# One RWKV layer: time-mix recurrence and channel-mix with layer norms

A Trainium2 kernel in raw Bass, and a series of changes to it. Each change is traced through the code, then its result is given.

The kernel runs one RWKV layer in float32 over groups of `GB` = 4 batch rows, each of 128 tokens by 512 channels. The sync engine loads the constants once, and loads and stores per group. The tensor engine fills three rotating PSUM banks, four `vb` banks and `y_ps`, the scalar engine evaluates functions and drains banks, the vector engine does norms, mixes and the scan, and GpSimd adds the mixes and multiplies the states by the receptance. Each engine runs its own program with its own loop over groups, and counted semaphores order them: `at(g, count, n)` gives the target `g * count + n`. Within a group, `claim` lets a bank be refilled only after the use three places earlier has been drained.

## The inputs

The reference program's inputs, by name, type and shape:

~~~text
x: float32 [64, 128, 512]
ctx_2048: float32 [64, 128, 512]
L0_xattn_ln1_w: float32 [512]
L0_xattn_ln1_b: float32 [512]
L0_xattn_ln2_w: float32 [512]
L0_xattn_ln2_b: float32 [512]
L0_xattn_maa_x: float32 [512]
L0_xattn_maa_w: float32 [512]
L0_xattn_maa_k: float32 [512]
L0_xattn_maa_v: float32 [512]
L0_xattn_maa_r: float32 [512]
L0_xattn_maa_g: float32 [512]
L0_xattn_maa_w1: float32 [512, 160]
L0_xattn_maa_w2: float32 [5, 32, 512]
L0_xattn_time_decay: float32 [512]
L0_xattn_decay_w1: float32 [512, 64]
L0_xattn_decay_w2: float32 [64, 512]
L0_xattn_faaaa: float32 [32, 16, 1]
L0_xattn_Wr: float32 [512, 512]
L0_xattn_Wk: float32 [512, 512]
L0_xattn_Wv: float32 [512, 512]
L0_xattn_Wg: float32 [512, 512]
L0_xattn_Wo: float32 [512, 512]
L0_xattn_gn_w: float32 [512]
L0_xattn_gn_b: float32 [512]
L0_xattn_fmaa_k: float32 [512]
L0_xattn_fmaa_r: float32 [512]
L0_xattn_fWk: float32 [512, 512]
L0_xattn_fWr: float32 [512, 512]
L0_xattn_fWv: float32 [512, 512]
~~~

## The kernel

This version passes the check below.

~~~python
from contextlib import ExitStack
import concourse.bass as bass
from concourse import mybir
F32 = mybir.dt.float32
ALU = mybir.AluOpType
ACT = mybir.ActivationFunctionType
P = 128
GB = 4
T = GB * P
CT = 4
C = CT * P
S = 16
HT = P // S
DM, DD = 32, 64
EPS = 1e-5
NF = 5
BANKS = 3
STEPS = CT * S
RING = 4
VECS = ["ln1_w", "ln1_b", "ln2_w", "ln2_b", "maa_x", "maa_w", "maa_k", "maa_v", "maa_r", "maa_g",
        "time_decay", "faaaa", "gn_w", "gn_b", "fmaa_k", "fmaa_r"]
MATS = ["Wr", "Wk", "Wv", "Wg", "Wo", "fWk", "fWr", "fWv"]
SELS = ["ident", "spread", "gather", "headsum", "center", "headmean"]
SELW = {"ident": P, "spread": 4 * P, "gather": 4 * 32, "headsum": P, "center": P, "headmean": P}
def general_uses():
    uses = [("state", "act")] + [(f"tr1_{c}", "act") for c in range(CT)] + [("lora0", "act"), ("lora1", "act")]
    def mix(f):
        return [(f"mix{f}_{c}", "dve") for c in range(CT)]
    def proj(f):
        return [(f"proj{f}_{c}", "act") for c in range(CT)]
    uses += mix(0) + mix(1) + [("decay_in", "act")] + proj(0) + mix(2) + proj(1) + mix(3) + proj(2)
    uses += mix(4) + proj(3) + proj(4)
    for c in range(CT):
        uses += [(f"bonus_{c}", "dve"), (f"center_{c}", "dve"), (f"var_{c}", "act")]
    uses += [(f"wo_{b}", "dve") for b in range(GB)] + [(f"tr2_{c}", "act") for c in range(CT)]
    uses += [(f"key_{c}", "act") for c in range(CT)]
    for b in range(GB):
        uses += [(f"recept_{b}", "act"), (f"value_{b}", "dve")]
    return uses
def rwkv_kernel(nc, x, ctx_in, vecs, mats, maa_w1, maa_w2, decay_w1, decay_w2, sels, out):
    NB = x.shape[0]
    NG = NB // GB
    uses = general_uses()
    order = {name: n for n, (name, _) in enumerate(uses)}
    who = dict(uses)
    rank = {name: sum(w == who[name] for _, w in uses[:n]) for name, n in order.items()}
    per = {w: sum(u[1] == w for u in uses) for w in ("act", "dve")}
    with ExitStack() as ctx:
        def sb(name, shape):
            return ctx.enter_context(nc.sbuf_tensor(name, shape, F32))
        def sem(name):
            return ctx.enter_context(nc.semaphore(name))
        vec = sb("vec", [P, len(VECS), CT])
        mat = {n: sb("m_" + n, [P, CT, C]) for n in MATS}
        w1 = sb("w1", [P, CT, NF * DM])
        w2a = sb("w2a", [4 * DM, C])
        w2b = sb("w2b", [DM, C])
        dw1 = sb("dw1", [P, CT, DD])
        dw2 = sb("dw2", [DD, C])
        sel = {n: sb("s_" + n, [P, SELW[n]]) for n in SELS}
        eps = sb("eps", [P, 1])
        spare = sb("spare", [P, 1])
        x_in = sb("x_in", [P, GB, C])
        x_res = sb("x_res", [P, GB, C])
        st_rows = sb("st_rows", [P, C])
        st_cols = sb("st_cols", [P, CT, 2, GB])
        s0 = sb("s0", [P, GB, CT, S])
        stats = sb("stats", [P, GB, 6])
        mv = sb("mv", [P, GB, 2])
        lnv = sb("lnv", [P, GB])
        rstd = sb("rstd", [P, GB])
        xa = sb("xa", [P, CT, GB, P + 1])
        sx = sb("sx", [P, CT, T])
        xz = [sb(f"xz{i}", [P, CT, T]) for i in range(2)]
        th0 = sb("th0", [4 * DM, T])
        th1 = sb("th1", [DM, T])
        dl = sb("dl", [DD, T])
        ew = sb("ew", [P, 2, T])
        w_sh = sb("w_sh", [P, CT, GB, P])
        k_pad = sb("k_pad", [P, CT, GB, P + 1])
        v_pad = sb("v_pad", [P, CT, GB, P + 1])
        r_sb = sb("r_sb", [P, CT, GB, P])
        g_sb = sb("g_sb", [P, CT, T])
        xn = g_sb[:, :, :]
        states = sb("states", [P, RING, GB, P])
        mixt = states[:, :, :, :].rearrange("p r b l -> p r (b l)")
        rr = mixt
        prods = sb("prods", [P, RING, T])
        rkf = sb("rkf", [P, GB, P])
        bon = sb("bon", [P, GB, P])
        y_sb = sb("y_sb", [P, T])
        ysq = sb("ysq", [P, T])
        lnr = ew[:, 0, :]
        rs = sb("rs", [P, T])
        z_sb = ysq
        yg = xz[1]
        x1 = x_res
        relu = ew
        kk = sx
        xk2, xr2 = xz
        bank = [ctx.enter_context(nc.psum_tensor(f"gen{i}", [P, T], F32)) for i in range(BANKS)]
        vb = [ctx.enter_context(nc.psum_tensor(f"vb{i}", [P, GB, P], F32)) for i in range(RING)]
        y_ps = ctx.enter_context(nc.psum_tensor("y_ps", [P, T], F32))
        const_in, x_landed, st_landed, s0_landed, res_landed, stored = (
            sem(n) for n in ("const_in", "x_landed", "st_landed", "s0_landed", "res_landed", "stored"))
        vec_in = sem("vec_in")
        preset = sem("preset")
        filled = sem("filled")
        act_drained = sem("act_drained")
        dve_drained = sem("dve_drained")
        stat = sem("stat")
        lnv_done = sem("lnv_done")
        rstd_done = sem("rstd_done")
        normed = sem("normed")
        shifted = sem("shifted")
        mixed_x = sem("mixed_x")
        mixed = sem("mixed")
        edge = sem("edge")
        decay_ready = sem("decay_ready")
        bcast, s0_put, kv, scanned, prodded, summed = (
            sem(n) for n in ("bcast", "s0_put", "kv", "scanned", "prodded", "summed"))
        bonus_in = sem("bonus_in")
        y_done = sem("y_done")
        squared = sem("squared")
        rs_ready = sem("rs_ready")
        yg_ready = sem("yg_ready")
        shifted2 = sem("shifted2")
        mixed2 = sem("mixed2")
        key_ready = sem("key_ready")
        gated = sem("gated")
        block = ctx.enter_context(nc.Block())
        def v_(name, c):
            return vec[:, VECS.index(name), c:c + 1]
        def at(g, count, n):
            return g * count + n
        def reuse(g, count, n, depth):
            return g * count + max(n + 1 - depth, 0)
        def fill_value(g, name):
            return at(g, len(uses), order[name] + 1)
        def wait_drained(eng, g, name):
            s, w = (act_drained, "act") if who[name] == "act" else (dve_drained, "dve")
            eng.wait_ge(s, at(g, per[w], rank[name] + 1))
        def gbank(name):
            return bank[order[name] % BANKS]
        shifted_view = [xa[:, c, :, 0:P] for c in range(CT)]
        token_view = [xa[:, c, :, 1:P + 1] for c in range(CT)]
        def b3(ap):
            return ap.rearrange("p (b l) -> p b l", b=GB)
        @block.sync
        def _(sp):
            n_const = [0]
            def const(dst, src):
                sp.dma_start(dst, src).then_inc(const_in, 16)
                n_const[0] += 1
            def load(g, first=False):
                if first:
                    sp.wait_ge(preset, 5)
                sp.dma_start(x_in[:, :, :], x[bass.ds(g * GB, GB)].rearrange("b l c -> l b c")).then_inc(x_landed, 16)
                for j in range(2):
                    sp.dma_start(st_rows[j * GB:(j + 1) * GB, :],
                                 ctx_in[bass.ds(g * GB, GB), j, :]).then_inc(st_landed, 16)
            def load_late(g):
                sp.wait_ge(s0_put, at(g, STEPS, 0))
                for b in range(GB):
                    sp.dma_start(s0[:, b, :, :], ctx_in[bass.ds(g * GB + b, 1), 2:2 + S, :].rearrange(
                        "b (ct hp) (hl s t) -> (b hp hl s) ct t", ct=CT, hl=2, t=S)).then_inc(s0_landed, 16)
                sp.wait_ge(stored, at(g, 16 * GB, 0))
                sp.dma_start(x_res[:, :, :], x[bass.ds(g * GB, GB)].rearrange("b l c -> l b c")).then_inc(res_landed, 16)
            def store(g):
                for b in range(GB):
                    sp.wait_ge(gated, at(g, GB, b + 1))
                    sp.dma_start(out[bass.ds(g * GB + b, 1)].rearrange("b l c -> (b l) c"),
                                 x1[:, b, :]).then_inc(stored, 16)
            load(0, True)
            const(sel["ident"][:, :], sels["ident"])
            sp.dma_start(vec[:, :, :], vecs).then_inc(vec_in, 16)
            const(w1[:, :, :], maa_w1)
            const(w2a[:, :], maa_w2[0:4 * DM, :])
            const(w2b[:, :], maa_w2[4 * DM:5 * DM, :])
            const(dw1[:, :, :], decay_w1)
            const(dw2[:, :], decay_w2)
            for n in SELS[1:]:
                const(sel[n][:, :], sels[n])
            for n in MATS:
                const(mat[n][:, :, :], mats[n])
            load_late(0)
            def after(g, last):
                if not last:
                    sp.wait_ge(normed, at(g, 2 * GB, GB))
                    wait_drained(sp, g, "state")
                    load(g + 1)
                store(g)
                if not last:
                    load_late(g + 1)
            with sp.Fori(0, NG - 1) as g:
                after(g, False)
            after(NG - 1, True)
            sp.wait_ge(stored, 16 * GB * NG)
        @block.tensor
        def _(pe):
            N_CONST = 6 + len(SELS) - 1 + len(MATS)
            pe.wait_ge(const_in, 16 * N_CONST)
            def claim(g, name):
                n = order[name]
                if n >= BANKS:
                    wait_drained(pe, g, uses[n - BANKS][0])
            def product(name, pairs, rows=P):
                dst = gbank(name)[0:rows, :]
                for n, (lhsT, rhs) in enumerate(pairs):
                    ins = pe.matmul(dst, lhsT, rhs, start=(n == 0), stop=(n == len(pairs) - 1))
                ins.then_inc(filled, 1)
            def turn(g, name, srcs):
                claim(g, name)
                for n, src in enumerate(srcs):
                    ins = pe.transpose(gbank(name)[:, n * P:(n + 1) * P], src, sel["ident"][:, :])
                ins.then_inc(filled, 1)
            def mix(g, f):
                for c in range(CT):
                    claim(g, f"mix{f}_{c}")
                    cs = slice(c * P, (c + 1) * P)
                    if f < 4:
                        q = slice(DM * f, DM * (f + 1))
                        product(f"mix{f}_{c}", [(w2a[q, cs], th0[q, :])])
                    else:
                        product(f"mix{f}_{c}", [(w2b[:, cs], th1[:, :])])
            def proj(g, f, name):
                src = xz[f % 2]
                for c in range(CT):
                    claim(g, f"proj{f}_{c}")
                    if c == 0:
                        pe.wait_ge(mixed, at(g, NF * CT, CT * (f + 1)))
                    product(f"proj{f}_{c}", [(mat[name][:, k, c * P:(c + 1) * P], src[:, k, :]) for k in range(CT)])
            def scan_bcast(g, m):
                c, i, q = m // S, m % S // 4, m % 4
                if m % S == 0:
                    wait_drained(pe, g, f"proj2_{c}")
                pe.wait_ge(scanned, reuse(g, STEPS, m, RING))
                pe.matmul(vb[q][:, :, :], sel["spread"][32 * q:32 * q + 32, i * P:(i + 1) * P],
                          v_pad[32 * q:32 * q + 32, c, :, 0:P], start=True, stop=True).then_inc(bcast, 1)
            def scan_sum(g, m):
                c, i, q = m // S, m % S // 4, m % 4
                if m % S == 0:
                    pe.wait_ge(y_done, at(g, CT, c))
                pe.wait_ge(prodded, at(g, STEPS, m + 1))
                pe.matmul(y_ps[32 * q:32 * q + 32, :], sel["gather"][:, 32 * i:32 * i + 32],
                          prods[:, m % RING, :], start=(i == 0), stop=(i == 3)).then_inc(summed, 1)
            def group(g):
                pe.wait_ge(act_drained, at(g, per["act"], 0))
                pe.wait_ge(dve_drained, at(g, per["dve"], 0))
                pe.wait_ge(st_landed, at(g, 32, 32))
                turn(g, "state", [st_rows[:, c * P:(c + 1) * P] for c in range(CT)])
                pe.wait_ge(normed, at(g, 2 * GB, GB))
                for c in range(CT):
                    turn(g, f"tr1_{c}", [xn[:, b, c * P:(c + 1) * P] for b in range(GB)])
                pe.wait_ge(mixed_x, at(g, CT, CT))
                claim(g, "lora0")
                product("lora0", [(w1[:, k, 0:P], xz[0][:, k, :]) for k in range(CT)])
                claim(g, "lora1")
                product("lora1", [(w1[:, k, P:P + DM], xz[0][:, k, :]) for k in range(CT)], DM)
                wait_drained(pe, g, "lora1")
                mix(g, 0)
                mix(g, 1)
                claim(g, "decay_in")
                pe.wait_ge(mixed, at(g, NF * CT, CT))
                product("decay_in", [(dw1[:, k, :], xz[0][:, k, :]) for k in range(CT)], DD)
                wait_drained(pe, g, "decay_in")
                for c in range(CT):
                    claim(g, f"proj0_{c}")
                    product(f"proj0_{c}", [(dw2[:, c * P:(c + 1) * P], dl[:, :])])
                mix(g, 2)
                proj(g, 1, "Wk")
                mix(g, 3)
                proj(g, 2, "Wv")
                mix(g, 4)
                proj(g, 3, "Wr")
                proj(g, 4, "Wg")
                for c in range(CT):
                    claim(g, f"bonus_{c}")
                    pe.wait_ge(bonus_in, at(g, CT, c + 1))
                    product(f"bonus_{c}", [(sel["headsum"][:, :], rkf[:, :, :])])
                    for j in range(S + RING - 1):
                        if j < S:
                            scan_bcast(g, c * S + j)
                        if j >= RING - 1:
                            scan_sum(g, c * S + j - RING + 1)
                    claim(g, f"center_{c}")
                    pe.wait_ge(y_done, at(g, CT, c + 1))
                    product(f"center_{c}", [(sel["center"][:, :], y_sb[:, :])])
                    claim(g, f"var_{c}")
                    pe.wait_ge(squared, at(g, CT, c + 1))
                    product(f"var_{c}", [(sel["headmean"][:, :], ysq[:, :])])
                pe.wait_ge(yg_ready, at(g, CT, CT))
                for b in range(GB):
                    claim(g, f"wo_{b}")
                    product(f"wo_{b}", [(yg[:, k, b * P:(b + 1) * P], mat["Wo"][:, k, :]) for k in range(CT)])
                pe.wait_ge(normed, at(g, 2 * GB, 2 * GB))
                for c in range(CT):
                    turn(g, f"tr2_{c}", [xn[:, b, c * P:(c + 1) * P] for b in range(GB)])
                pe.wait_ge(mixed2, at(g, 2 * CT, 2 * CT))
                for c in range(CT):
                    claim(g, f"key_{c}")
                    product(f"key_{c}", [(mat["fWk"][:, k, c * P:(c + 1) * P], xk2[:, k, :]) for k in range(CT)])
                for b in range(GB):
                    claim(g, f"recept_{b}")
                    product(f"recept_{b}", [(xr2[:, k, b * P:(b + 1) * P], mat["fWr"][:, k, :]) for k in range(CT)])
                    if b == 0:
                        pe.wait_ge(key_ready, at(g, CT, CT))
                    claim(g, f"value_{b}")
                    product(f"value_{b}", [(kk[:, k, b * P:(b + 1) * P], mat["fWv"][:, k, :]) for k in range(CT)])
            with pe.Fori(0, NG) as g:
                group(g)
        @block.scalar
        def _(act):
            act.wait_ge(vec_in, 16)
            act.wait_ge(preset, 5)
            def full(g, name):
                act.wait_ge(filled, fill_value(g, name))
            def layernorm_rstd(g, n):
                act.wait_ge(stat, at(g, 4 * GB, 2 * GB * (n + 1)))
                act.activation(lnv[:, :], mv[:, :, 1], ACT.Ln, bias=eps[:, :]).then_inc(lnv_done, 1)
                act.wait_ge(lnv_done, at(g, 2, n + 1))
                act.activation(rstd[:, :], lnv[:, :], ACT.Exp, scale=-0.5).then_inc(rstd_done, 1)
            def channel_major(g, n, w, b, c):
                full(g, f"tr{n}_{c}")
                act.activation(token_view[c], b3(gbank(f"tr{n}_{c}")[:, :]), ACT.Identity, bias=v_(b, c),
                               scale=v_(w, c)).then_inc(act_drained, 1)
            def group(g):
                full(g, "state")
                act.activation(st_cols[:, :, :, :].rearrange("p c j b -> p c (j b)"),
                               gbank("state")[:, :].rearrange("p (c n) -> p c n", c=CT)[:, :, 0:2 * GB], ACT.Copy).then_inc(act_drained, 1)
                wait_drained(act, g, "state")
                act.wait_ge(shifted2, at(g, CT, 0))
                act.wait_ge(mixed2, at(g, 2 * CT, 0))
                act.activation(xa[:, :, :, 0], st_cols[:, :, 1, :], ACT.Copy).then_inc(edge, 1)
                layernorm_rstd(g, 0)
                for c in range(CT):
                    channel_major(g, 1, "ln1_w", "ln1_b", c)
                full(g, "lora0")
                act.activation(th0[:, :], gbank("lora0")[:, :], ACT.Tanh).then_inc(act_drained, 1)
                full(g, "lora1")
                act.activation(th1[:, :], gbank("lora1")[0:DM, :], ACT.Tanh).then_inc(act_drained, 1)
                full(g, "decay_in")
                act.activation(dl[:, :], gbank("decay_in")[0:DD, :], ACT.Tanh).then_inc(act_drained, 1)
                for c in range(CT):
                    name = f"proj0_{c}"
                    full(g, name)
                    act.wait_ge(decay_ready, at(g, CT, c - 1) if c > 1 else at(g, CT, 0))
                    act.activation(ew[:, c % 2, :], gbank(name)[:, :], ACT.Exp,
                                   bias=v_("time_decay", c)).then_inc(act_drained, 1)
                    wait_drained(act, g, name)
                    act.activation(w_sh[:, c, :, 1:P], b3(ew[:, c % 2, :])[:, :, 0:P - 1], ACT.Exp,
                                   scale=-1.0).then_inc(decay_ready, 1)
                for f, dst in ((1, k_pad), (2, v_pad)):
                    for c in range(CT):
                        full(g, f"proj{f}_{c}")
                        act.activation(dst[:, c, :, 1:P + 1], b3(gbank(f"proj{f}_{c}")[:, :]),
                                       ACT.Copy).then_inc(act_drained, 1)
                for c in range(CT):
                    full(g, f"proj3_{c}")
                    act.activation(r_sb[:, c, :, :], b3(gbank(f"proj3_{c}")[:, :]), ACT.Copy).then_inc(act_drained, 1)
                for c in range(CT):
                    full(g, f"proj4_{c}")
                    act.activation(g_sb[:, c, :], gbank(f"proj4_{c}")[:, :], ACT.Silu).then_inc(act_drained, 1)
                act.wait_ge(s0_landed, at(g, 16 * GB, 16 * GB))
                for c in range(CT):
                    for j in range(S):
                        m, i, q = c * S + j, j // 4, j % 4
                        act.wait_ge(bcast, at(g, STEPS, m + 1))
                        act.activation(vb[q][:, :, 0], s0[:, :, c, 4 * q + i], ACT.Copy).then_inc(s0_put, 1)
                    full(g, f"center_{c}")
                    act.activation(ysq[:, :], gbank(f"center_{c}")[:, :], ACT.Square).then_inc(squared, 1)
                    full(g, f"var_{c}")
                    act.activation(lnr, gbank(f"var_{c}")[:, :], ACT.Ln, bias=eps[:, :]).then_inc(act_drained, 1)
                    wait_drained(act, g, f"var_{c}")
                    act.activation(rs[:, :], lnr, ACT.Exp, scale=-0.5).then_inc(rs_ready, 1)
                act.activation(xa[:, :, :, 0], st_cols[:, :, 0, :], ACT.Copy).then_inc(edge, 1)
                layernorm_rstd(g, 1)
                for c in range(CT):
                    channel_major(g, 2, "ln2_w", "ln2_b", c)
                for c in range(CT):
                    full(g, f"key_{c}")
                    act.wait_ge(key_ready, at(g, CT, c - 1) if c > 1 else at(g, CT, 0))
                    act.activation(relu[:, c % 2, :], gbank(f"key_{c}")[:, :], ACT.Relu).then_inc(act_drained, 1)
                    wait_drained(act, g, f"key_{c}")
                    act.activation(kk[:, c, :], relu[:, c % 2, :], ACT.Square).then_inc(key_ready, 1)
                for b in range(GB):
                    full(g, f"recept_{b}")
                    if b >= 2:
                        act.wait_ge(gated, at(g, GB, b - 1))
                    else:
                        act.wait_ge(gated, at(g, GB, 0))
                    act.activation(rr[:, b % 2, :], gbank(f"recept_{b}")[:, :], ACT.Sigmoid).then_inc(act_drained, 1)
            with act.Fori(0, NG) as g:
                group(g)
        @block.vector
        def _(dve):
            dve.memset(st_rows[:, :], 0.0).then_inc(preset, 1)
            dve.memset(eps[:, :], EPS).then_inc(preset, 1)
            dve.memset(w_sh[:, :, :, 0], 0.0).then_inc(preset, 1)
            dve.memset(k_pad[:, :, :, 0], 1.0).then_inc(preset, 1)
            dve.memset(v_pad[:, :, :, 0], 0.0).then_inc(preset, 1)
            dve.wait_ge(preset, 5)
            dve.wait_ge(vec_in, 16)
            def layernorm(g, n, src):
                for b in range(GB):
                    dve.bn_stats(stats[:, b, :], src(b)).then_inc(stat, 1)
                dve.wait_ge(stat, at(g, 4 * GB, 2 * GB * n + GB))
                dve.memset(spare[:, :], 0.0)
                for b in range(GB):
                    dve.bn_aggr(mv[:, b, :], stats[:, b, :]).then_inc(stat, 1)
                dve.wait_ge(stat, at(g, 4 * GB, 2 * GB * (n + 1)))
                dve.wait_ge(rstd_done, at(g, 2, n + 1))
            def group(g):
                dve.wait_ge(x_landed, at(g, 16, 16))
                layernorm(g, 0, lambda b: x_in[:, b, :])
                for b in range(GB):
                    dve.tensor_scalar(xn[:, b, :], x_in[:, b, :], mv[:, b, 0:1], rstd[:, b:b + 1],
                                      ALU.subtract, ALU.mult).then_inc(normed, 1)
                dve.wait_ge(edge, at(g, 2, 1))
                dve.wait_ge(filled, at(g, len(uses), 0))
                for c in range(CT):
                    wait_drained(dve, g, f"tr1_{c}")
                    dve.tensor_tensor(b3(sx[:, c, :]), shifted_view[c], token_view[c], ALU.subtract).then_inc(shifted, 1)
                for c in range(CT):
                    dve.wait_ge(shifted, at(g, CT, c + 1))
                    dve.scalar_tensor_tensor(out=b3(xz[0][:, c, :]), in0=b3(sx[:, c, :]), scalar=v_("maa_x", c),
                                             in1=token_view[c], op0=ALU.mult, op1=ALU.add).then_inc(mixed_x, 1)
                for f, name in enumerate(("maa_w", "maa_k", "maa_v", "maa_r", "maa_g")):
                    for c in range(CT):
                        n = f * CT + c
                        dve.wait_ge(filled, fill_value(g, f"mix{f}_{c}"))
                        dve.wait_ge(mixed, reuse(g, NF * CT, n, RING))
                        dve.scalar_tensor_tensor(out=mixt[:, n % RING, :], in0=gbank(f"mix{f}_{c}")[:, :],
                                                 scalar=v_(name, c), in1=sx[:, c, :], op0=ALU.add,
                                                 op1=ALU.mult).then_inc(dve_drained, 1)
                for c in range(CT):
                    wait_drained(dve, g, f"proj3_{c}")
                    dve.scalar_tensor_tensor(out=rkf[:, :, :], in0=r_sb[:, c, :, :], scalar=v_("faaaa", c),
                                             in1=k_pad[:, c, :, 1:P + 1], op0=ALU.mult, op1=ALU.mult).then_inc(bonus_in, 1)
                    dve.wait_ge(decay_ready, at(g, CT, c + 1))
                    dve.wait_ge(filled, fill_value(g, f"bonus_{c}"))
                    dve.tensor_tensor(bon[:, :, :], b3(gbank(f"bonus_{c}")[:, :]), v_pad[:, c, :, 1:P + 1],
                                      ALU.mult).then_inc(dve_drained, 1)
                    for j in range(S + 1):
                        m = c * S + j
                        if j < S:
                            dve.wait_ge(s0_put, at(g, STEPS, m + 1))
                            dve.tensor_tensor(vb[m % RING][:, :, :], vb[m % RING][:, :, :], k_pad[:, c, :, 0:P],
                                              ALU.mult).then_inc(kv, 1)
                        if j >= 1:
                            m -= 1
                            dve.wait_ge(kv, at(g, STEPS, m + 1))
                            dve.wait_ge(prodded, reuse(g, STEPS, m, RING))
                            dve.tensor_tensor_scan(states[:, m % RING, :, :].rearrange("p b l -> p (b l)"),
                                                   w_sh[:, c, :, :].rearrange("p b l -> p (b l)"),
                                                   vb[m % RING][:, :, :].rearrange("p b l -> p (b l)"),
                                                   0.0, ALU.mult, ALU.add).then_inc(scanned, 1)
                    dve.wait_ge(summed, at(g, STEPS, (c + 1) * S))
                    wait_drained(dve, g, f"bonus_{c}")
                    dve.tensor_tensor(y_sb[:, :], y_ps[:, :], bon[:, :, :].rearrange("p b l -> p (b l)"),
                                      ALU.add).then_inc(y_done, 1)
                    dve.wait_ge(rs_ready, at(g, CT, c + 1))
                    dve.scalar_tensor_tensor(out=z_sb[:, :], in0=gbank(f"center_{c}")[:, :], scalar=v_("gn_w", c),
                                             in1=rs[:, :], op0=ALU.mult, op1=ALU.mult).then_inc(dve_drained, 1)
                    wait_drained(dve, g, f"center_{c}")
                    wait_drained(dve, g, f"proj4_{c}")
                    dve.scalar_tensor_tensor(out=yg[:, c, :], in0=z_sb[:, :], scalar=v_("gn_b", c),
                                             in1=g_sb[:, c, :], op0=ALU.add, op1=ALU.mult).then_inc(yg_ready, 1)
                dve.wait_ge(res_landed, at(g, 16, 16))
                def residual(b):
                    dve.wait_ge(filled, fill_value(g, f"wo_{b}"))
                    dve.tensor_tensor(x1[:, b, :], gbank(f"wo_{b}")[:, :], x_res[:, b, :], ALU.add).then_inc(dve_drained, 1)
                    wait_drained(dve, g, f"wo_{b}")
                    return x1[:, b, :]
                layernorm(g, 1, residual)
                for b in range(GB):
                    dve.tensor_scalar(xn[:, b, :], x1[:, b, :], mv[:, b, 0:1], rstd[:, b:b + 1],
                                      ALU.subtract, ALU.mult).then_inc(normed, 1)
                dve.wait_ge(edge, at(g, 2, 2))
                for c in range(CT):
                    wait_drained(dve, g, f"tr2_{c}")
                    dve.tensor_tensor(b3(kk[:, c, :]), shifted_view[c], token_view[c],
                                      ALU.subtract).then_inc(shifted2, 1)
                for c in range(CT):
                    dve.wait_ge(shifted2, at(g, CT, c + 1))
                    for dst, name in ((xk2, "fmaa_k"), (xr2, "fmaa_r")):
                        dve.scalar_tensor_tensor(out=b3(dst[:, c, :]), in0=b3(kk[:, c, :]), scalar=v_(name, c),
                                                 in1=token_view[c], op0=ALU.mult, op1=ALU.add).then_inc(mixed2, 1)
                for b in range(GB):
                    dve.wait_ge(filled, fill_value(g, f"value_{b}"))
                    wait_drained(dve, g, f"recept_{b}")
                    dve.tensor_tensor(rr[:, b % 2, :], gbank(f"value_{b}")[:, :], rr[:, b % 2, :],
                                      ALU.mult).then_inc(dve_drained, 1)
                    wait_drained(dve, g, f"value_{b}")
                    dve.tensor_tensor(x1[:, b, :], rr[:, b % 2, :], x1[:, b, :], ALU.add).then_inc(gated, 1)
            with dve.Fori(0, NG) as g:
                group(g)
        @block.gpsimd
        def _(pool):
            def group(g):
                for f in range(NF):
                    for c in range(CT):
                        n = f * CT + c
                        pool.wait_ge(dve_drained, at(g, per["dve"], rank[f"mix{f}_{c}"] + 1))
                        if c == 0 and f == 0:
                            wait_drained(pool, g, "lora1")
                        if c == 0 and f == 1:
                            pool.wait_ge(filled, at(g, len(uses), 0))
                        if c == 0 and f >= 2:
                            last = "decay_in" if f == 2 else f"proj{f - 2}_{CT - 1}"
                            pool.wait_ge(filled, fill_value(g, last))
                        pool.tensor_tensor(b3(xz[f % 2][:, c, :]), b3(mixt[:, n % RING, :]), token_view[c],
                                           ALU.add).then_inc(mixed, 1)
                for m in range(STEPS):
                    if m % S == 0:
                        wait_drained(pool, g, f"proj3_{m // S}")
                    pool.wait_ge(scanned, at(g, STEPS, m + 1))
                    pool.wait_ge(summed, reuse(g, STEPS, m, RING))
                    pool.tensor_tensor(b3(prods[:, m % RING, :]), states[:, m % RING, :, :],
                                       r_sb[:, m // S, :, :], ALU.mult).then_inc(prodded, 1)
            with pool.Fori(0, NG) as g:
                group(g)
def kernel(**inputs):
    import numpy as np
    import concourse.bacc as bacc
    from concourse.bass_utils import run_bass_kernel_spmd
    def arr(name):
        return np.asarray(inputs["L0_xattn_" + name])
    def perm(a, axis):
        a = np.moveaxis(a, axis, 0)
        a = a.reshape(CT, HT, S, *a.shape[1:]).swapaxes(1, 2).reshape(a.shape)
        return np.moveaxis(a, 0, axis)
    def tiles(a):
        return np.ascontiguousarray(a.reshape(CT, P, -1).transpose(1, 0, 2))
    arrays = {"x": np.ascontiguousarray(inputs["x"]), "ctx_in": np.ascontiguousarray(inputs["ctx_2048"])}
    cols = [perm(arr(n), 0) if n in ("gn_w", "gn_b") else arr(n).reshape(C) for n in VECS]
    arrays["vecs"] = np.ascontiguousarray(np.stack(cols).reshape(len(VECS), CT, P).transpose(2, 0, 1))
    for n in MATS:
        w = arr(n).T
        if n in ("Wv", "Wg"):
            w = perm(w, 1)
        if n == "Wo":
            w = perm(w, 0)
        arrays["m_" + n] = tiles(w)
    arrays["maa_w1"] = tiles(arr("maa_w1"))
    arrays["maa_w2"] = np.ascontiguousarray(arr("maa_w2").reshape(NF * DM, C))
    arrays["decay_w1"] = tiles(arr("decay_w1"))
    arrays["decay_w2"] = np.ascontiguousarray(arr("decay_w2"))
    head_n, s_n = np.arange(P) // S, np.arange(P) % S
    t_y, head_y = np.arange(P) // HT, np.arange(P) % HT
    same_ny = (head_n[:, None] == head_y[None, :])
    same_yy = (head_y[:, None] == head_y[None, :])
    spread = np.stack([(t_y % 4 == i)[:, None] & same_ny.T for i in range(4)], 1)
    local = np.arange(32)
    gather = np.stack([(local // HT == i)[None, :] & (head_n[:, None] == (local % HT)[None, :]) for i in range(4)], 1)
    consts = {"ident": np.eye(P), "spread": spread.reshape(P, 4 * P), "gather": gather.reshape(P, 128),
              "headsum": same_ny, "center": np.eye(P) - same_yy / S, "headmean": same_yy / S}
    for n in SELS:
        arrays["s_" + n] = np.ascontiguousarray(consts[n].astype(np.float32))
    nc = bacc.Bacc("TRN2", target_bir_lowering=False, num_devices=1)
    ap = {n: nc.dram_tensor("in_" + n, a.shape, F32, kind="ExternalInput").ap() for n, a in arrays.items()}
    shape = inputs["x"].shape
    out = nc.dram_tensor("out_y", shape, F32, kind="ExternalOutput").ap()
    rwkv_kernel(nc, ap["x"], ap["ctx_in"], ap["vecs"], {n: ap["m_" + n] for n in MATS}, ap["maa_w1"], ap["maa_w2"],
                ap["decay_w1"], ap["decay_w2"], {n: ap["s_" + n] for n in SELS}, out)
    r = run_bass_kernel_spmd(nc, [{"in_" + n: a for n, a in arrays.items()}], core_ids=[0])
    return r.results[0]["out_y"]
~~~

## The check

Each version is built for the chip and then run in the instruction-level simulator with its race detector on. The run must end, and the outputs must be finite and agree with the reference within bounds. A version can fail by a data race (a PSUM bank conflict among them), a semaphore race, a deadlock, NaN or inf, wrong values, a read of memory that it has not written, or a refusal by the build. The simulator fills memory that was never written with NaN and refuses most reads of bytes that still belong to an earlier tile.

## Change 1, to the kernel above

~~~diff
--- before.py
+++ after.py
@@ -137,6 +137,9 @@
             return g * count + max(n + 1 - depth, 0)
         def fill_value(g, name):
             return at(g, len(uses), order[name] + 1)
+        def wait_if(eng, s, value):
+            if not (isinstance(value, int) and value <= 0):
+                eng.wait_ge(s, value)
         def wait_drained(eng, g, name):
             s, w = (act_drained, "act") if who[name] == "act" else (dve_drained, "dve")
             eng.wait_ge(s, at(g, per[w], rank[name] + 1))
@@ -160,11 +163,11 @@
                     sp.dma_start(st_rows[j * GB:(j + 1) * GB, :],
                                  ctx_in[bass.ds(g * GB, GB), j, :]).then_inc(st_landed, 16)
             def load_late(g):
-                sp.wait_ge(s0_put, at(g, STEPS, 0))
+                wait_if(sp, s0_put, at(g, STEPS, 0))
                 for b in range(GB):
                     sp.dma_start(s0[:, b, :, :], ctx_in[bass.ds(g * GB + b, 1), 2:2 + S, :].rearrange(
                         "b (ct hp) (hl s t) -> (b hp hl s) ct t", ct=CT, hl=2, t=S)).then_inc(s0_landed, 16)
-                sp.wait_ge(stored, at(g, 16 * GB, 0))
+                wait_if(sp, stored, at(g, 16 * GB, 0))
                 sp.dma_start(x_res[:, :, :], x[bass.ds(g * GB, GB)].rearrange("b l c -> l b c")).then_inc(res_landed, 16)
             def store(g):
                 for b in range(GB):
@@ -192,7 +195,8 @@
                 store(g)
                 if not last:
                     load_late(g + 1)
-            with sp.Fori(0, NG - 1) as g:
+            after(0, False)
+            with sp.Fori(1, NG - 1) as g:
                 after(g, False)
             after(NG - 1, True)
             sp.wait_ge(stored, 16 * GB * NG)
@@ -379,7 +383,7 @@
                     channel_major(g, 2, "ln2_w", "ln2_b", c)
                 for c in range(CT):
                     full(g, f"key_{c}")
-                    act.wait_ge(key_ready, at(g, CT, c - 1) if c > 1 else at(g, CT, 0))
+                    wait_if(act, key_ready, at(g, CT, c - 1) if c > 1 else at(g, CT, 0))
                     act.activation(relu[:, c % 2, :], gbank(f"key_{c}")[:, :], ACT.Relu).then_inc(act_drained, 1)
                     wait_drained(act, g, f"key_{c}")
                     act.activation(kk[:, c, :], relu[:, c % 2, :], ACT.Square).then_inc(key_ready, 1)
@@ -388,9 +392,10 @@
                     if b >= 2:
                         act.wait_ge(gated, at(g, GB, b - 1))
                     else:
-                        act.wait_ge(gated, at(g, GB, 0))
+                        wait_if(act, gated, at(g, GB, 0))
                     act.activation(rr[:, b % 2, :], gbank(f"recept_{b}")[:, :], ACT.Sigmoid).then_inc(act_drained, 1)
-            with act.Fori(0, NG) as g:
+            group(0)
+            with act.Fori(1, NG) as g:
                 group(g)
         @block.vector
         def _(dve):
~~~

The change adds `wait_if`, which omits a wait whose target is a Python integer of zero or less, and peels group 0 out of the sync and scalar loops. Two things are to be checked: whether every wait that `wait_if` omits in group 0 guards nothing written or read earlier, and whether the peeled calls and the shortened `Fori` ranges together cover each group exactly once.

`load_late(0)` has targets `at(0, 64, 0)` = 0 on `s0_put` and on `stored`. It makes the first writes of `s0` and `x_res`, whose readers stand behind `s0_landed` and `res_landed`. In the scalar `group(0)` the `key_ready` target is 0 for `c` = 0 and 1, then 1 and 2; the `gated` target is 0 for `b` = 0 and 1.

`relu` is `ew`, whose last reader is the Exp that raises `rs_ready`. The vector engine waits for that before `yg_ready`, and `wo_b`, `tr2_c` and `key_c` follow. `rr` is `states`, last read by GpSimd, which reaches `recept_b` through `prodded`, `summed` and `y_done`. A wait at 0 holds nothing, and none of these accesses depended on one.

`after(0, False)` calls `load_late(1)` with targets of 64, which are emitted; targets built from a register are no Python integers and are emitted too. For `NG` of three or more, sync runs 0, then 1 to `NG - 2`, then `NG - 1`, and scalar runs 0, then 1 to `NG - 1`. Each group comes once, and 64 counts of `stored` per group meet `16 * GB * NG`.

Verdict: it passes the check.

Result: the version passed the check.

## Change 2, on top of change 1

~~~diff
--- before.py
+++ after.py
@@ -238,19 +238,19 @@
                 c, i, q = m // S, m % S // 4, m % 4
                 if m % S == 0:
                     wait_drained(pe, g, f"proj2_{c}")
-                pe.wait_ge(scanned, reuse(g, STEPS, m, RING))
+                wait_if(pe, scanned, reuse(g, STEPS, m, RING))
                 pe.matmul(vb[q][:, :, :], sel["spread"][32 * q:32 * q + 32, i * P:(i + 1) * P],
                           v_pad[32 * q:32 * q + 32, c, :, 0:P], start=True, stop=True).then_inc(bcast, 1)
             def scan_sum(g, m):
                 c, i, q = m // S, m % S // 4, m % 4
                 if m % S == 0:
-                    pe.wait_ge(y_done, at(g, CT, c))
+                    wait_if(pe, y_done, at(g, CT, c))
                 pe.wait_ge(prodded, at(g, STEPS, m + 1))
                 pe.matmul(y_ps[32 * q:32 * q + 32, :], sel["gather"][:, 32 * i:32 * i + 32],
                           prods[:, m % RING, :], start=(i == 0), stop=(i == 3)).then_inc(summed, 1)
             def group(g):
-                pe.wait_ge(act_drained, at(g, per["act"], 0))
-                pe.wait_ge(dve_drained, at(g, per["dve"], 0))
+                wait_if(pe, act_drained, at(g, per["act"], 0))
+                wait_if(pe, dve_drained, at(g, per["dve"], 0))
                 pe.wait_ge(st_landed, at(g, 32, 32))
                 turn(g, "state", [st_rows[:, c * P:(c + 1) * P] for c in range(CT)])
                 pe.wait_ge(normed, at(g, 2 * GB, GB))
@@ -315,7 +315,7 @@
                 group(g)
         @block.scalar
         def _(act):
-            act.wait_ge(vec_in, 16)
+            act.wait_ge(const_in, 32)
             act.wait_ge(preset, 5)
             def full(g, name):
                 act.wait_ge(filled, fill_value(g, name))
@@ -333,8 +333,8 @@
                 act.activation(st_cols[:, :, :, :].rearrange("p c j b -> p c (j b)"),
                                gbank("state")[:, :].rearrange("p (c n) -> p c n", c=CT)[:, :, 0:2 * GB], ACT.Copy).then_inc(act_drained, 1)
                 wait_drained(act, g, "state")
-                act.wait_ge(shifted2, at(g, CT, 0))
-                act.wait_ge(mixed2, at(g, 2 * CT, 0))
+                wait_if(act, shifted2, at(g, CT, 0))
+                wait_if(act, mixed2, at(g, 2 * CT, 0))
                 act.activation(xa[:, :, :, 0], st_cols[:, :, 1, :], ACT.Copy).then_inc(edge, 1)
                 layernorm_rstd(g, 0)
                 for c in range(CT):
@@ -348,7 +348,7 @@
                 for c in range(CT):
                     name = f"proj0_{c}"
                     full(g, name)
-                    act.wait_ge(decay_ready, at(g, CT, c - 1) if c > 1 else at(g, CT, 0))
+                    wait_if(act, decay_ready, at(g, CT, c - 1) if c > 1 else at(g, CT, 0))
                     act.activation(ew[:, c % 2, :], gbank(name)[:, :], ACT.Exp,
                                    bias=v_("time_decay", c)).then_inc(act_drained, 1)
                     wait_drained(act, g, name)
@@ -422,7 +422,7 @@
                     dve.tensor_scalar(xn[:, b, :], x_in[:, b, :], mv[:, b, 0:1], rstd[:, b:b + 1],
                                       ALU.subtract, ALU.mult).then_inc(normed, 1)
                 dve.wait_ge(edge, at(g, 2, 1))
-                dve.wait_ge(filled, at(g, len(uses), 0))
+                wait_if(dve, filled, at(g, len(uses), 0))
                 for c in range(CT):
                     wait_drained(dve, g, f"tr1_{c}")
                     dve.tensor_tensor(b3(sx[:, c, :]), shifted_view[c], token_view[c], ALU.subtract).then_inc(shifted, 1)
@@ -434,7 +434,7 @@
                     for c in range(CT):
                         n = f * CT + c
                         dve.wait_ge(filled, fill_value(g, f"mix{f}_{c}"))
-                        dve.wait_ge(mixed, reuse(g, NF * CT, n, RING))
+                        wait_if(dve, mixed, reuse(g, NF * CT, n, RING))
                         dve.scalar_tensor_tensor(out=mixt[:, n % RING, :], in0=gbank(f"mix{f}_{c}")[:, :],
                                                  scalar=v_(name, c), in1=sx[:, c, :], op0=ALU.add,
                                                  op1=ALU.mult).then_inc(dve_drained, 1)
@@ -455,7 +455,7 @@
                         if j >= 1:
                             m -= 1
                             dve.wait_ge(kv, at(g, STEPS, m + 1))
-                            dve.wait_ge(prodded, reuse(g, STEPS, m, RING))
+                            wait_if(dve, prodded, reuse(g, STEPS, m, RING))
                             dve.tensor_tensor_scan(states[:, m % RING, :, :].rearrange("p b l -> p (b l)"),
                                                    w_sh[:, c, :, :].rearrange("p b l -> p (b l)"),
                                                    vb[m % RING][:, :, :].rearrange("p b l -> p (b l)"),
@@ -498,7 +498,8 @@
                                       ALU.mult).then_inc(dve_drained, 1)
                     wait_drained(dve, g, f"value_{b}")
                     dve.tensor_tensor(x1[:, b, :], rr[:, b % 2, :], x1[:, b, :], ALU.add).then_inc(gated, 1)
-            with dve.Fori(0, NG) as g:
+            group(0)
+            with dve.Fori(1, NG) as g:
                 group(g)
         @block.gpsimd
         def _(pool):
@@ -510,7 +511,7 @@
                         if c == 0 and f == 0:
                             wait_drained(pool, g, "lora1")
                         if c == 0 and f == 1:
-                            pool.wait_ge(filled, at(g, len(uses), 0))
+                            wait_if(pool, filled, at(g, len(uses), 0))
                         if c == 0 and f >= 2:
                             last = "decay_in" if f == 2 else f"proj{f - 2}_{CT - 1}"
                             pool.wait_ge(filled, fill_value(g, last))
@@ -520,10 +521,11 @@
                     if m % S == 0:
                         wait_drained(pool, g, f"proj3_{m // S}")
                     pool.wait_ge(scanned, at(g, STEPS, m + 1))
-                    pool.wait_ge(summed, reuse(g, STEPS, m, RING))
+                    wait_if(pool, summed, reuse(g, STEPS, m, RING))
                     pool.tensor_tensor(b3(prods[:, m % RING, :]), states[:, m % RING, :, :],
                                        r_sb[:, m // S, :, :], ALU.mult).then_inc(prodded, 1)
-            with pool.Fori(0, NG) as g:
+            group(0)
+            with pool.Fori(1, NG) as g:
                 group(g)
 def kernel(**inputs):
     import numpy as np
~~~

The change peels group 0 on the vector and GpSimd engines, turns more waits into `wait_if`, and makes the scalar engine wait for `const_in` at 32 instead of `vec_in` at 16. Two things are to be checked: whether the scalar engine's wait on `const_in` at 32 is well ordered and its reads of `vec` follow that load, and whether each wait omitted in group 0 protects no earlier access.

`const` gives every load `.then_inc(const_in, 16)`: `ident`, `w1`, `w2a`, `w2b`, `dw1`, `dw2`, five selectors and eight matrices, 19 loads with no wait between them. `vec` counts on `vec_in`. The Trainium skill, page "DMA: Bandwidth & Descriptors", states that completion is not FIFO per issuing engine and that DMAs in flight on one semaphore fill each other's count.

So `act.wait_ge(const_in, 32)` can be met by `ident` and `w1` or by any later loads; only the full 304 names one set. That is a semaphore race, and the check fails there. A chip would not be harmed: the scalar reads of `vec` begin in `channel_major` after `full`, the transposes follow `normed`, and the vector engine raises `normed` after `dve.wait_ge(vec_in, 16)`.

The waits omitted in group 0 have target 0: `filled`, `mixed` for `n` = 0 to 3, `prodded` and `summed` for `m` = 0 to 3, `shifted2`, `mixed2`, and `decay_ready` for `c` = 0 and 1. Such a wait held nothing. The tensor loop keeps a register `g`, so its waits are emitted.

Verdict: it fails with a semaphore race.

Result: the version failed with a semaphore race.

~~~text
SemaphoreRace: Activation (I-1128) waits for semaphore $100 const_in >= 32, which can be met by SP (I-56) (incremented it to 16), SP (I-58) (incremented it to 32) and also by SP (I-67) (incremented it to 176), SP (I-68) (incremented it to 192): on hardware the wait may pass after either.
~~~

## Change 3, on top of change 1

~~~diff
--- before.py
+++ after.py
@@ -249,8 +249,8 @@
                 pe.matmul(y_ps[32 * q:32 * q + 32, :], sel["gather"][:, 32 * i:32 * i + 32],
                           prods[:, m % RING, :], start=(i == 0), stop=(i == 3)).then_inc(summed, 1)
             def group(g):
-                pe.wait_ge(act_drained, at(g, per["act"], 0))
-                pe.wait_ge(dve_drained, at(g, per["dve"], 0))
+                wait_if(pe, act_drained, at(g, per["act"], 0))
+                wait_if(pe, dve_drained, at(g, per["dve"], 0))
                 pe.wait_ge(st_landed, at(g, 32, 32))
                 turn(g, "state", [st_rows[:, c * P:(c + 1) * P] for c in range(CT)])
                 pe.wait_ge(normed, at(g, 2 * GB, GB))
@@ -311,7 +311,8 @@
                         pe.wait_ge(key_ready, at(g, CT, CT))
                     claim(g, f"value_{b}")
                     product(f"value_{b}", [(kk[:, k, b * P:(b + 1) * P], mat["fWv"][:, k, :]) for k in range(CT)])
-            with pe.Fori(0, NG) as g:
+            group(0)
+            with pe.Fori(1, NG) as g:
                 group(g)
         @block.scalar
         def _(act):
@@ -333,8 +334,8 @@
                 act.activation(st_cols[:, :, :, :].rearrange("p c j b -> p c (j b)"),
                                gbank("state")[:, :].rearrange("p (c n) -> p c n", c=CT)[:, :, 0:2 * GB], ACT.Copy).then_inc(act_drained, 1)
                 wait_drained(act, g, "state")
-                act.wait_ge(shifted2, at(g, CT, 0))
-                act.wait_ge(mixed2, at(g, 2 * CT, 0))
+                wait_if(act, shifted2, at(g, CT, 0))
+                wait_if(act, mixed2, at(g, 2 * CT, 0))
                 act.activation(xa[:, :, :, 0], st_cols[:, :, 1, :], ACT.Copy).then_inc(edge, 1)
                 layernorm_rstd(g, 0)
                 for c in range(CT):
@@ -348,7 +349,7 @@
                 for c in range(CT):
                     name = f"proj0_{c}"
                     full(g, name)
-                    act.wait_ge(decay_ready, at(g, CT, c - 1) if c > 1 else at(g, CT, 0))
+                    wait_if(act, decay_ready, at(g, CT, c - 1) if c > 1 else at(g, CT, 0))
                     act.activation(ew[:, c % 2, :], gbank(name)[:, :], ACT.Exp,
                                    bias=v_("time_decay", c)).then_inc(act_drained, 1)
                     wait_drained(act, g, name)
@@ -422,7 +423,7 @@
                     dve.tensor_scalar(xn[:, b, :], x_in[:, b, :], mv[:, b, 0:1], rstd[:, b:b + 1],
                                       ALU.subtract, ALU.mult).then_inc(normed, 1)
                 dve.wait_ge(edge, at(g, 2, 1))
-                dve.wait_ge(filled, at(g, len(uses), 0))
+                wait_if(dve, filled, at(g, len(uses), 0))
                 for c in range(CT):
                     wait_drained(dve, g, f"tr1_{c}")
                     dve.tensor_tensor(b3(sx[:, c, :]), shifted_view[c], token_view[c], ALU.subtract).then_inc(shifted, 1)
@@ -434,7 +435,7 @@
                     for c in range(CT):
                         n = f * CT + c
                         dve.wait_ge(filled, fill_value(g, f"mix{f}_{c}"))
-                        dve.wait_ge(mixed, reuse(g, NF * CT, n, RING))
+                        wait_if(dve, mixed, reuse(g, NF * CT, n, RING))
                         dve.scalar_tensor_tensor(out=mixt[:, n % RING, :], in0=gbank(f"mix{f}_{c}")[:, :],
                                                  scalar=v_(name, c), in1=sx[:, c, :], op0=ALU.add,
                                                  op1=ALU.mult).then_inc(dve_drained, 1)
@@ -455,7 +456,7 @@
                         if j >= 1:
                             m -= 1
                             dve.wait_ge(kv, at(g, STEPS, m + 1))
-                            dve.wait_ge(prodded, reuse(g, STEPS, m, RING))
+                            wait_if(dve, prodded, reuse(g, STEPS, m, RING))
                             dve.tensor_tensor_scan(states[:, m % RING, :, :].rearrange("p b l -> p (b l)"),
                                                    w_sh[:, c, :, :].rearrange("p b l -> p (b l)"),
                                                    vb[m % RING][:, :, :].rearrange("p b l -> p (b l)"),
@@ -498,7 +499,8 @@
                                       ALU.mult).then_inc(dve_drained, 1)
                     wait_drained(dve, g, f"value_{b}")
                     dve.tensor_tensor(x1[:, b, :], rr[:, b % 2, :], x1[:, b, :], ALU.add).then_inc(gated, 1)
-            with dve.Fori(0, NG) as g:
+            group(0)
+            with dve.Fori(1, NG) as g:
                 group(g)
         @block.gpsimd
         def _(pool):
@@ -510,7 +512,7 @@
                         if c == 0 and f == 0:
                             wait_drained(pool, g, "lora1")
                         if c == 0 and f == 1:
-                            pool.wait_ge(filled, at(g, len(uses), 0))
+                            wait_if(pool, filled, at(g, len(uses), 0))
                         if c == 0 and f >= 2:
                             last = "decay_in" if f == 2 else f"proj{f - 2}_{CT - 1}"
                             pool.wait_ge(filled, fill_value(g, last))
@@ -520,10 +522,11 @@
                     if m % S == 0:
                         wait_drained(pool, g, f"proj3_{m // S}")
                     pool.wait_ge(scanned, at(g, STEPS, m + 1))
-                    pool.wait_ge(summed, reuse(g, STEPS, m, RING))
+                    wait_if(pool, summed, reuse(g, STEPS, m, RING))
                     pool.tensor_tensor(b3(prods[:, m % RING, :]), states[:, m % RING, :, :],
                                        r_sb[:, m // S, :, :], ALU.mult).then_inc(prodded, 1)
-            with pool.Fori(0, NG) as g:
+            group(0)
+            with pool.Fori(1, NG) as g:
                 group(g)
 def kernel(**inputs):
     import numpy as np
~~~

The change peels group 0 out of the tensor, vector and GpSimd loops and turns their start-of-run waits, with several on the scalar engine, into `wait_if`. Two things are to be checked: whether each wait omitted in group 0 has a target that its semaphore meets from the start, and whether `group(0)` followed by `Fori(1, NG)` leaves every later semaphore target in step with its increments.

In `group(0)` the omitted waits on `act_drained`, `dve_drained`, `shifted2`, `mixed2` and `filled` have target 0, as do `decay_ready` for `c` = 0 and 1, `mixed` for `n` = 0 to 3, and `prodded` and `summed` for `m` = 0 to 3. Each is met before any increment. They stand before first uses of the banks, the edge column of `xa`, `sx`, `xz[1]`, both `ew` slots, `mixt` and `prods`.

Only `states` was used earlier in the group, as `mixt`. GpSimd's last read of it brings `mixed` to 20, which `proj(g, 4, "Wg")` awaits before `bonus_0`, and the vector engine waits for `bonus_0` before its first scan. No omitted wait carried an order.

`wait_if` removes waits and never an increment. One call of the groups adds 80 to `filled`, 44 to `act_drained`, 36 to `dve_drained`, 20 to `mixed` and 64 to `scanned`, `prodded` and `summed`. For `g` = 1, `at` starts from exactly these counts. `group(0)` and then `Fori(1, NG)` trace the same function for 0 to `NG - 1`, so every later target stays in step.

Verdict: it passes the check.

Result: the version passed the check.

## Change 4, to the kernel above

~~~diff
--- before.py
+++ after.py
@@ -59,10 +59,9 @@
         dw2 = sb("dw2", [DD, C])
         sel = {n: sb("s_" + n, [P, SELW[n]]) for n in SELS}
         eps = sb("eps", [P, 1])
-        spare = sb("spare", [P, 1])
         x_in = sb("x_in", [P, GB, C])
         x_res = sb("x_res", [P, GB, C])
-        st_rows = sb("st_rows", [P, C])
+        st_rows = sb("st_rows", [2 * GB, C])
         st_cols = sb("st_cols", [P, CT, 2, GB])
         s0 = sb("s0", [P, GB, CT, S])
         stats = sb("stats", [P, GB, 6])
@@ -103,7 +102,6 @@
         y_ps = ctx.enter_context(nc.psum_tensor("y_ps", [P, T], F32))
         const_in, x_landed, st_landed, s0_landed, res_landed, stored = (
             sem(n) for n in ("const_in", "x_landed", "st_landed", "s0_landed", "res_landed", "stored"))
-        vec_in = sem("vec_in")
         preset = sem("preset")
         filled = sem("filled")
         act_drained = sem("act_drained")
@@ -152,9 +150,7 @@
             def const(dst, src):
                 sp.dma_start(dst, src).then_inc(const_in, 16)
                 n_const[0] += 1
-            def load(g, first=False):
-                if first:
-                    sp.wait_ge(preset, 5)
+            def load(g):
                 sp.dma_start(x_in[:, :, :], x[bass.ds(g * GB, GB)].rearrange("b l c -> l b c")).then_inc(x_landed, 16)
                 for j in range(2):
                     sp.dma_start(st_rows[j * GB:(j + 1) * GB, :],
@@ -171,9 +167,9 @@
                     sp.wait_ge(gated, at(g, GB, b + 1))
                     sp.dma_start(out[bass.ds(g * GB + b, 1)].rearrange("b l c -> (b l) c"),
                                  x1[:, b, :]).then_inc(stored, 16)
-            load(0, True)
+            load(0)
             const(sel["ident"][:, :], sels["ident"])
-            sp.dma_start(vec[:, :, :], vecs).then_inc(vec_in, 16)
+            const(vec[:, :, :], vecs)
             const(w1[:, :, :], maa_w1)
             const(w2a[:, :], maa_w2[0:4 * DM, :])
             const(w2b[:, :], maa_w2[4 * DM:5 * DM, :])
@@ -198,7 +194,7 @@
             sp.wait_ge(stored, 16 * GB * NG)
         @block.tensor
         def _(pe):
-            N_CONST = 6 + len(SELS) - 1 + len(MATS)
+            N_CONST = 7 + len(SELS) - 1 + len(MATS)
             pe.wait_ge(const_in, 16 * N_CONST)
             def claim(g, name):
                 n = order[name]
@@ -209,10 +205,11 @@
                 for n, (lhsT, rhs) in enumerate(pairs):
                     ins = pe.matmul(dst, lhsT, rhs, start=(n == 0), stop=(n == len(pairs) - 1))
                 ins.then_inc(filled, 1)
-            def turn(g, name, srcs):
+            def turn(g, name, srcs, width=P):
                 claim(g, name)
                 for n, src in enumerate(srcs):
-                    ins = pe.transpose(gbank(name)[:, n * P:(n + 1) * P], src, sel["ident"][:, :])
+                    ins = pe.transpose(gbank(name)[:, n * width:(n + 1) * width], src,
+                                       sel["ident"][0:src.shape[0], 0:src.shape[0]])
                 ins.then_inc(filled, 1)
             def mix(g, f):
                 for c in range(CT):
@@ -248,7 +245,7 @@
                 pe.wait_ge(act_drained, at(g, per["act"], 0))
                 pe.wait_ge(dve_drained, at(g, per["dve"], 0))
                 pe.wait_ge(st_landed, at(g, 32, 32))
-                turn(g, "state", [st_rows[:, c * P:(c + 1) * P] for c in range(CT)])
+                turn(g, "state", [st_rows[:, c * P:(c + 1) * P] for c in range(CT)], 2 * GB)
                 pe.wait_ge(normed, at(g, 2 * GB, GB))
                 for c in range(CT):
                     turn(g, f"tr1_{c}", [xn[:, b, c * P:(c + 1) * P] for b in range(GB)])
@@ -311,8 +308,8 @@
                 group(g)
         @block.scalar
         def _(act):
-            act.wait_ge(vec_in, 16)
-            act.wait_ge(preset, 5)
+            act.wait_ge(const_in, 32)
+            act.wait_ge(preset, 4)
             def full(g, name):
                 act.wait_ge(filled, fill_value(g, name))
             def layernorm_rstd(g, n):
@@ -326,8 +323,8 @@
                                scale=v_(w, c)).then_inc(act_drained, 1)
             def group(g):
                 full(g, "state")
-                act.activation(st_cols[:, :, :, :].rearrange("p c j b -> p c (j b)"),
-                               gbank("state")[:, :].rearrange("p (c n) -> p c n", c=CT)[:, :, 0:2 * GB], ACT.Copy).then_inc(act_drained, 1)
+                act.activation(st_cols[:, :, :, :].rearrange("p c j b -> p (c j b)"),
+                               gbank("state")[:, 0:CT * 2 * GB], ACT.Copy).then_inc(act_drained, 1)
                 wait_drained(act, g, "state")
                 act.wait_ge(shifted2, at(g, CT, 0))
                 act.wait_ge(mixed2, at(g, 2 * CT, 0))
@@ -394,19 +391,17 @@
                 group(g)
         @block.vector
         def _(dve):
-            dve.memset(st_rows[:, :], 0.0).then_inc(preset, 1)
             dve.memset(eps[:, :], EPS).then_inc(preset, 1)
             dve.memset(w_sh[:, :, :, 0], 0.0).then_inc(preset, 1)
             dve.memset(k_pad[:, :, :, 0], 1.0).then_inc(preset, 1)
             dve.memset(v_pad[:, :, :, 0], 0.0).then_inc(preset, 1)
-            dve.wait_ge(preset, 5)
-            dve.wait_ge(vec_in, 16)
+            dve.wait_ge(preset, 4)
+            dve.wait_ge(const_in, 32)
             def layernorm(g, n, src):
                 for b in range(GB):
-                    dve.bn_stats(stats[:, b, :], src(b)).then_inc(stat, 1)
-                dve.wait_ge(stat, at(g, 4 * GB, 2 * GB * n + GB))
-                dve.memset(spare[:, :], 0.0)
-                for b in range(GB):
+                    rows = src(b)
+                    dve.bn_stats(stats[:, b, :], rows).then_inc(stat, 1)
+                    dve.wait_ge(stat, at(g, 4 * GB, 2 * GB * n + 2 * b + 1))
                     dve.bn_aggr(mv[:, b, :], stats[:, b, :]).then_inc(stat, 1)
                 dve.wait_ge(stat, at(g, 4 * GB, 2 * GB * (n + 1)))
                 dve.wait_ge(rstd_done, at(g, 2, n + 1))
~~~

The change shrinks `st_rows` to `2 * GB` rows, packs the "state" transposes, counts the `vec` load on `const_in`, and interleaves `bn_stats` with `bn_aggr`. Two things are to be checked: whether `const_in` at 32 proves that `vec` has landed while other loads increment the same semaphore, and whether the packed "state" columns match the order in which `st_cols` is filled.

`const` now issues `ident`, `vec`, `w1`, `w2a`, `w2b`, `dw1`, `dw2`, five selectors and eight matrices: 20 loads of 16, which agree with `N_CONST` = 20 and 320. They are issued without a wait between them. The Trainium skill, page "DMA: Bandwidth & Descriptors", states that DMAs in flight on one semaphore fill each other's count, so an intermediate value does not tell which data landed.

`act.wait_ge(const_in, 32)` is meant for `ident` and `vec`, yet any two of the 20 loads can bring the count to 32. It proves nothing about `vec` and is a semaphore race; `dve.wait_ge(const_in, 32)` has the same fault. A chip would not be harmed: both engines first read `vec` behind the `tr1` transposes, and the tensor engine issues those after its wait at 320.

The "state" transposes take 8 rows, row `j * GB + b`, into columns `8 * c` to `8 * c + 7`. The 32 columns run in the order c, j, b, which is the order of `st_cols` in "p (c j b)". That place holds, and the check fails at the wait.

Verdict: it fails with a semaphore race.

Result: the version failed with a semaphore race.

~~~text
SemaphoreRace: Activation (I-1108) waits for semaphore $100 const_in >= 32, which can be met by SP (I-55) (incremented it to 16), SP (I-56) (incremented it to 32) and also by SP (I-64) (incremented it to 160), SP (I-65) (incremented it to 176): on hardware the wait may pass after either.
~~~

## Change 5, on top of change 3

~~~diff
--- before.py
+++ after.py
@@ -238,13 +238,13 @@
                 c, i, q = m // S, m % S // 4, m % 4
                 if m % S == 0:
                     wait_drained(pe, g, f"proj2_{c}")
-                pe.wait_ge(scanned, reuse(g, STEPS, m, RING))
+                wait_if(pe, scanned, reuse(g, STEPS, m, RING))
                 pe.matmul(vb[q][:, :, :], sel["spread"][32 * q:32 * q + 32, i * P:(i + 1) * P],
                           v_pad[32 * q:32 * q + 32, c, :, 0:P], start=True, stop=True).then_inc(bcast, 1)
             def scan_sum(g, m):
                 c, i, q = m // S, m % S // 4, m % 4
                 if m % S == 0:
-                    pe.wait_ge(y_done, at(g, CT, c))
+                    wait_if(pe, y_done, at(g, CT, c))
                 pe.wait_ge(prodded, at(g, STEPS, m + 1))
                 pe.matmul(y_ps[32 * q:32 * q + 32, :], sel["gather"][:, 32 * i:32 * i + 32],
                           prods[:, m % RING, :], start=(i == 0), stop=(i == 3)).then_inc(summed, 1)
~~~

The change turns the tensor engine's wait on `scanned` in `scan_bcast` and its wait on `y_done` in `scan_sum` into `wait_if`. Two things are to be checked: whether the first `RING` writes of `vb` and the first write of `y_ps` in group 0 need no earlier reader to finish, and whether both waits are still emitted for later steps and for groups with a register `g`.

`vb` is four PSUM tensors of 512 fp32 columns, one bank each, and step `m` writes `vb[q]` with `q = m % 4`. For `g` = 0, `reuse(0, 64, m, 4)` is `max(m - 3, 0)`, so the `scanned` wait is omitted for `m` = 0 to 3 only. These are the first writes of the four banks; the scalar write of column 0 waits for `bcast`, and the vector product and scan follow `s0_put` and `kv`. `y_ps` has its own bank, and `at(0, 4, c)` is 0 only for `c` = 0, before the first `gather` matmul. Its only reader, the add that raises `y_done`, waits for `summed` at 16. No earlier reader exists in either case.

In `group(0)` step `m` = 4 gets target 1, so the scan of step 0 has finished with `vb[0]`, and so on up to 60 at `m` = 63. `c` = 1, 2 and 3 wait for `y_done` at 1, 2 and 3.

In `Fori(1, NG)` `g` is a register, so `g * count + ...` is no Python integer and `wait_if` emits the `scanned` wait at every step, including the one at `g * 64` for `m` = 0, and the `y_done` wait at every step with `m % S == 0`. Every reuse of `vb` and `y_ps` stays ordered.

Verdict: it passes the check.

Result: the version passed the check.
